# A change to a kernel

A Trainium2 kernel in raw Bass. Each change is traced through the code before it is run; then its result is given, and at the end why.

## The inputs

From the reference program:

~~~python
kernel_name = 'mk_seq_preln_d1_jaxref_r8_a8c573'
_drawn_inputs = setup_inputs
def setup_inputs(seed: int=0):
    np.random.seed(seed)
    _w = jnp.asarray
    def _L0_attn_setup():
        import jax, jax.numpy as jnp
        import numpy as np
        B, T, E, H = (2, 256, 128, 16)
        D = E // H
        key = jax.random.key(seed)
        k = jax.random.split(key, 6)
        return {'x': jax.random.normal(k[0], (B, T, E), dtype=jnp.float32), 'w_att_val': jax.random.normal(k[1], (H, D, D), dtype=jnp.float32) * (6.0 / D) ** 0.5, 'wv_w': jax.random.normal(k[2], (E, E), dtype=jnp.float32) * E ** (-0.5), 'wv_b': jnp.zeros((E,), dtype=jnp.float32), 'out_w': jax.random.normal(k[3], (E, E), dtype=jnp.float32) * E ** (-0.5), 'out_b': jnp.zeros((E,), dtype=jnp.float32)}
    _L0_attn_in = _L0_attn_setup()
    def _L0_ffn_setup():
        import jax, jax.numpy as jnp
        import numpy as np
        B, T, C, E, K, CAP, H = (8, 256, 128, 8, 2, 512, 512)
        key = jax.random.key(seed)
        ks = jax.random.split(key, 6)
        s = 0.02
        return {'x': jax.random.normal(ks[0], (B, T, C), jnp.float32), 'rw1': s * jax.random.normal(ks[1], (C, H), jnp.float32), 'rb1': jnp.zeros((H,), jnp.float32), 'rw2': s * jax.random.normal(ks[2], (H, E), jnp.float32), 'rb2': jnp.zeros((E,), jnp.float32), 'ew1': s * jax.random.normal(ks[3], (E, C, H), jnp.float32), 'eb1': jnp.zeros((E, H), jnp.float32), 'ew2': s * jax.random.normal(ks[4], (E, H, C), jnp.float32), 'eb2': jnp.zeros((E, C), jnp.float32)}
    _L0_ffn_in = _L0_ffn_setup()
    _d = {'L0_attn_x': _L0_attn_in['x'], 'L0_attn_w_att_val': _L0_attn_in['w_att_val'], 'L0_attn_wv_w': _L0_attn_in['wv_w'], 'L0_attn_wv_b': _L0_attn_in['wv_b'], 'L0_attn_out_w': _L0_attn_in['out_w'], 'L0_attn_out_b': _L0_attn_in['out_b'], 'L0_ffn_rw1': _L0_ffn_in['rw1'], 'L0_ffn_rb1': _L0_ffn_in['rb1'], 'L0_ffn_rw2': _L0_ffn_in['rw2'], 'L0_ffn_rb2': _L0_ffn_in['rb2'], 'L0_ffn_ew1': _L0_ffn_in['ew1'], 'L0_ffn_eb1': _L0_ffn_in['eb1'], 'L0_ffn_ew2': _L0_ffn_in['ew2'], 'L0_ffn_eb2': _L0_ffn_in['eb2']}
    _x0 = _d['L0_attn_x']
    _d['L0_attn_x'] = jax.random.normal(jax.random.fold_in(jax.random.key(seed), 1), (8, 512, 128), dtype=_x0.dtype)
    del _x0
    return _d
def setup_inputs(seed=0):
    import zlib
    import numpy as np
    out = dict(_drawn_inputs(seed))
    spreads = {'L0_attn_wv_b': (0.0, 0.1),
     'L0_attn_out_b': (0.0, 0.1),
     'L0_ffn_rb1': (0.0, 0.1),
     'L0_ffn_rb2': (0.0, 0.1),
     'L0_ffn_eb1': (0.0, 0.757),
     'L0_ffn_eb2': (0.0, 0.1)}
    factors = {'L0_ffn_ew1': 2.693}
    for name, (base, spread) in spreads.items():
        noise = np.random.default_rng([zlib.crc32(name.encode()), seed]).standard_normal(out[name].shape)
        drawn = base * np.exp(spread * noise) if base else spread * noise
        out[name] = jnp.asarray(drawn.astype(out[name].dtype))
    for name, factor in factors.items():
        out[name] = (out[name] * factor).astype(out[name].dtype)
    return out
~~~

## The kernel

This version passes the check below. Parts that the changes do not touch are left out, as marked.

~~~python
from contextlib import ExitStack
import concourse.bass as bass
from concourse import mybir
F32 = mybir.dt.float32
BF16 = mybir.dt.bfloat16
I32 = mybir.dt.int32
U32 = mybir.dt.uint32
ALU = mybir.AluOpType
ACT = mybir.ActivationFunctionType
AXIS = mybir.AxisListType
P = 128
NB, T, C = 8, 512, 128
NH, D = 16, 8
TT = T // P
HG = 4
GB = NH // HG
NG = NB * GB
STACK = 64
PARTS = 6
MROW = PARTS * D
NE, CAP, HID = 8, 512, 512
HC = HID // P
NTOK = NB * T
REC = C + 2
RECS = 3
SCALE = float(D) ** -0.5
EPS = 1e-5
DROPPED = float(1 << 20)
SLOTS = 8
VSTEP = 25
UNITS = HG * TT
PAIRS = HG * TT // 2
ACT_BANKS, BANK_ACC, SIDE_BANKS = 3, 3, 4
SMALL = [
# ... lines 35 to 40 left out
SMALL_APART = [
    (1, 6, "rank", "dve", -2, 0), (3, 4, "rank", "dve", -2, 0), (3, 4, "zT", "act", 2, 0), (3, 6, "qv", "act", 2, 0),
]
ROUTE = {(0, 3): (2, 3), (0, 5): (4, 5), (0, 6): (6,), (0, 7): (7,),
         (2, 0): (8,), (2, 1): (9,), (2, 2): (10,), (2, 3): (11,), (2, 5): (12,), (2, 6): (13,),
         (3, 0): (14,), (3, 1): (15,), (3, 2): (16,), (3, 5): (17, 18), (3, 6): (19, 20), (3, 7): (21,)}
ROUTE_APART = {(0, 3): (2, 3), (0, 5): (4, 5, 6, 7), (0, 6): (8, 9, 10), (0, 7): (11, 12, 13),
               (1, 5): (14, 15), (1, 7): (17, 18, 19, 20, 21)}
E_GAP, E_GAP_APART = (2, 4), (1, 1)
def live(i, n):
    return 0 <= i < n
def need(eng, sem, count):
    if count > 0:
        eng.wait_ge(sem, count)
def apart(name, i, part):
    return name == "rank" and i in (NB - 2, NB - 1) or name in ("zT", "qv") and part == 0 and i in (0, 1)
def pieces(b, g):
    if b == NB:
        table = {0: [(3, range(0, 5))], 1: [(3, range(5, 8))]}
    elif b == NB + 1:
        table = {0: [(3, range(0, 8))]}
    else:
        table = {1: [(3, range(0, 2))], 2: [(3, range(2, 5))], 3: [(3, range(5, 8))]}
    return [(behind, rows) for behind, rows in table.get(g, []) if b - behind >= 0]
def small_uses(G, j):
    b, g = G // GB, G % GB
    uses = []
# ... lines 68 to 77 left out
def plain_of(G, j):
    return (G + 1, j + PAIRS - 2) if j < 2 else (G + 2, j - 2)
FIRST, LAST = -2 * GB, NG + 2 * GB
# ... lines 81 to 83 left out
    def turn(key, reader):
        bank = len(side) % SIDE_BANKS
        read[reader] += 1
        side[key] = bank, read[reader], used.get(bank)
        used[bank] = reader, read[reader]
    for G in range(FIRST, LAST):
# ... lines 90 to 101 left out
ACT_TURN, SIDE, LIGHT, READS = turns()
def act_turn(name, i, part=0):
    return ACT_TURN[name, i, part] + 1 if i >= 0 else 0
def max_turn(X, n):
    return SIDE["plain", X, n][1] if X >= 0 else 0
def light_turn(name, i, part=0):
    return LIGHT[name, i, part] if i >= 0 else 0
def light_reads(name, i, part=0):
    return SIDE[name, i, part][1] if i >= 0 else 0
def half(i):
    return i // 2
def build(nc, x, w_att, wv_w, wv_b, out_w, out_b, rw1, rb1, rw2, rb2, ew1, eb1, ew2, eb2, out):
    rec_d = nc.dram_tensor("dispatched_rows", (NE * CAP, REC), F32).ap()
    y_d = nc.dram_tensor("expert_rows", (2 * NTOK, C), F32).ap()
# ... lines 116 to 119 left out
    with ExitStack() as ctx:
        def sb(name, shape, dt=F32):
            return ctx.enter_context(nc.sbuf_tensor(name, shape, dt))
        def sem(name):
            return ctx.enter_context(nc.semaphore(name))
        ident = sb("ident", [P, P])
        identb = sb("identb", [P, P], BF16)
        before = sb("before", [P, P], BF16)
        onesb = sb("onesb", [P, P], BF16)
        w_small = sb("w_small", [P, D])
        w_qv = sb("w_qv", [P, 2, C])
        w_raw = sb("w_raw", [P, 2, C])
        w_out = sb("w_out", [P, C])
        bv_col = sb("bv_col", [P, 1])
        bv_all = sb("bv_all", [P, P])
        bo_raw = sb("bo_raw", [P, C])
        bo_row = sb("bo_row", [P, C])
        b_raw = sb("b_raw", [NE * HC + HC, P])
        b_hid = sb("b_hid", [P, NE * HC + HC])
# ... lines 139 to 157 left out
        ka = [sb(f"ka{i}", [P, 2, TT, 2, STACK], BF16) for i in range(2)]
# ... lines 159 to 167 left out
        x2_all = sb("x2_all", [P, NB, TT, C])
        stat_b = sb("stat_b", [P, TT, 6])
        mv_b = sb("mv_b", [P, TT, 2])
        ln_b = sb("ln_b", [P, 3, TT])
# ... lines 172 to 198 left out
        blank = sb("blank", [P, 1, TT, REC])
# ... lines 200 to 205 left out
        xT = [sb(f"xT{i}", [P, CAP]) for i in range(2)]
        hT = [sb(f"hT{i}", [P, HC, CAP]) for i in range(2)]
        y = q
        f_y = [probs[:, c // 2, 2 * (c % 2):2 * (c % 2) + 2, :].rearrange("p k (t c) -> p k t c", t=TT)
               for c in range(NB)]
        ps = ctx.enter_context(nc.psum_tensor("ps", [P, 8, 512], F32))
        acc = ps[:, BANK_ACC, :]
        def act_bank(name, i, part=0):
            return ps[:, ACT_TURN[name, i, part] % ACT_BANKS, :]
        def side_bank(name, i, part=0):
            return ps[:, BANK_ACC + 1 + SIDE[name, i, part][0], :]
        att_in, raw_in, loaded, small_in = sem("att_in"), sem("raw_in"), sem("loaded"), sem("small_in")
        bias_in = sem("bias_in")
        x0_in, x_rest_in = sem("x0_in"), sem("x_rest_in")
        rec_blank, y_blank = sem("rec_blank"), sem("y_blank")
        rec_out = [sem(f"rec_out{i}") for i in range(RECS)]
        pool_c, dve_c, act_c, pe_c = sem("pool_c"), sem("dve_c"), sem("act_c"), sem("pe_c")
# ... lines 223 to 231 left out
        xbo_done, stat_b_done, y_norm = sem("xbo_done"), sem("stat_b_done"), sem("y_norm")
        gap_done, egap_done, mask_done, route_done = (sem("gap_done"), sem("egap_done"), sem("mask_done"),
                                                      sem("route_done"))
        setup_q, split_q, max_q, ln_q, ln2_q, dest_q = (sem("setup_q"), sem("split_q"), sem("max_q"),
                                                        sem("ln_q"), sem("ln2_q"), sem("dest_q"))
        ln0_q, half_set = sem("ln0_q"), sem("half_set")
        st_q, st2_q, inv_q, route_q = sem("st_q"), sem("st2_q"), sem("inv_q"), sem("route_q")
        gates_done, places_q = sem("gates_done"), sem("places_q")
        den_done, gates_q, lower_out = sem("den_done"), sem("gates_q"), sem("lower_out")
        def two(name):
            return [sem(f"{name}{r}") for r in range(2)]
        w1_in, w2_in, rl_in, y_out = two("w1_in"), two("w2_in"), two("rl_in"), two("y_out")
        xT_full, xT_done = sem("xT_full"), sem("xT_done")
        h_full, h_act, h_dve = sem("h_full"), sem("h_act"), sem("h_dve")
        y_tile, y_full, y_bias, y_done, meta_done = sem("y_tile"), sem("y_full"), sem("y_bias"), sem("y_done"), sem("meta_done")
        f_in, done_out = [[sem(f"f_in{k}{c}") for c in range(NB)] for k in range(2)], sem("done_out")
        f_sum, f_done = sem("f_sum"), sem("f_done")
        def landed(sems, X):
            n = len(sems)
            return sems[X % n], 16 * (X // n + 1)
        block = ctx.enter_context(nc.Block())
        @block.sync
        def _(sp):
            sp.dma_start(x_all[:, 0, :, :], x_in[0]).then_inc(x0_in, 16)
            sp.dma_start(w_small[:, :], w_att.rearrange("h d e -> (h d) e")).then_inc(att_in, 16)
            sp.dma_start(w_raw[:, 0, :], wv_w).then_inc(raw_in, 16)
            sp.dma_start(w_raw[:, 1, :], out_w).then_inc(raw_in, 16)
            sp.dma_start(b_raw[0:NE * HC, :], eb1.rearrange("e (c p) -> (e c) p", p=P)).then_inc(bias_in, 16)
            sp.dma_start(b_raw[NE * HC:NE * HC + HC, :], rb1.rearrange("(c p) -> c p", p=P)).then_inc(bias_in, 16)
            for b in range(1, NB):
                sp.dma_start(x_all[:, b, :, :], x_in[b]).then_inc(x_rest_in, 16)
            def weights_2(e, r):
                sp.dma_start(w2[r][:, :, :], ew2[e].rearrange("(c p) n -> p c n", p=P)).then_inc(w2_in[r], 16)
                sp.dma_start(b2[r][:, :, :], eb2[bass.ds(e, 1), :].rearrange("(a b) c -> a b c", a=1)
                             .broadcast_to([P, 1, C])).then_inc(w2_in[r], 16)
            def stacked(dst):
                return dst[:, :, :].rearrange("p a (t c) -> p (a t) c", c=P)
            def flat(src):
                return src[:, :, :, :, :].rearrange("p a t i c -> p (a t i c)")
            def keys(X):
                sp.wait_ge(split_k_done, X + 1)
                need(sp, act_full, act_turn("exp", X - 4, UNITS - 1))
                sp.dma_start_transpose(stacked(ks[X % 4]), flat(ka[X % 2])).then_inc(kT_in[X % 4], 16)
            def queries(X):
                sp.wait_ge(split_done, X + 1)
                need(sp, dve_full, max_turn(X - 2, UNITS - 1))
                sp.dma_start_transpose(stacked(qs[X % 2]), flat(qa[X % 4])).then_inc(qT_in[X % 2], 16)
            def queries_less_maxima(X):
                sp.wait_ge(m_done, X + 1)
                need(sp, act_full, act_turn("exp", X - 2, UNITS - 1))
                sp.dma_start_transpose(stacked(qm[X % 2]), flat(qa[X % 4])).then_inc(mT_in[X % 2], 16)
            def blanks(n):
                if n < NE // 2:
                    sp.dma_start(rec_d.rearrange("(p e n) r -> p e n r", p=P, n=TT)[:, 2 * n:2 * n + 2, :, :],
                                 blank[:, :, :, :].broadcast_to([P, 2, TT, REC])).then_inc(rec_blank, 16)
                else:
                    for k in range(2):
                        sp.dma_start(y_v[n - NE // 2][:, k, :, :], blank[:, 0, :, 0:C]).then_inc(y_blank, 16)
            for G in range(FIRST, LAST):
                if live(G + 3, NG):
# ... lines 292 to 304 left out
            def rows(e, r):
                need(sp, xT_full, e - 1)
                need(sp, meta_done, e - 1)
                sp.dma_start(rec_l[r][:, :, :], rec_v[NE - 1 - e]).then_inc(rl_in[r], 16)
            def expert(e, r):
                rows(e, r)
                need(sp, h_full, HC * (e - 1))
                sp.dma_start(w1[r][:, :], ew1[e]).then_inc(w1_in[r], 16)
                need(sp, y_bias, 2 * (e - 1))
                weights_2(e, r)
            def rows_in(i, done):
                batches = (NB - 1 - i) // RECS + 1
                return 16 * 2 * TT * batches - (16 * TT * (1 if done else 2) if (NB - 1) % RECS == i else 0)
            for i in range(RECS):
                sp.wait_ge(rec_out[i], rows_in(i, False))
            sp.wait_ge(lower_out, 16 * TT)
            rows(0, 0)
            sp.wait_ge(rec_out[(NB - 1) % RECS], rows_in((NB - 1) % RECS, True))
            rows(1, 1)
            for e in range(2, NE):
                expert(e, e % 2)
            for k in range(2):
                for r in range(2):
                    sp.wait_ge(y_out[r], 16 * TT * (NE // 2 - (r if k == 0 else 0)))
                for c in range(NB):
                    sp.dma_start(f_y[c][:, k, :, :], y_v[c][:, k, :, :]).then_inc(f_in[k][c], 16)
            sp.wait_ge(done_out, 16 * NB)
        @block.tensor
        def _(pe):
            pe.wait_ge(pool_c, 1)
            def raw_weights():
                pe.wait_ge(raw_in, 16 * 2)
                pe.transpose(acc[:, 0:P], w_raw[:, 0, :], ident[:, :])
                pe.transpose(acc[:, P:2 * P], w_raw[:, 1, :], ident[:, :]).then_inc(pe_c, 1)
                pe.wait_ge(act_c, 1)
                pe.wait_ge(pool_c, 2)
            def raw_biases():
                pe.wait_ge(bias_in, 16 * 2)
                pe.transpose(acc[:, 2 * P:2 * P + NE * HC + HC], b_raw[:, :],
                             ident[0:NE * HC + HC, 0:NE * HC + HC]).then_inc(pe_c, 1)
                pe.wait_ge(act_c, 2)
                pe.wait_ge(pool_c, 5)
                pe.matmul(acc[:, 0:C], bv_all[:, :], w_out[:, :], start=True, stop=True).then_inc(pe_c, 1)
                pe.wait_ge(dve_c, 3)
                pe.matmul(acc, blank[:, 0, 0, 0:P], blank[:, 0, :, 0:C], start=True, stop=True)
            def score(G, j, i):
                st, pair = j // 2, j % 2
                if j == 0 and i == 0:
                    pe.wait_ge(*landed(mT_in, G))
                need(pe, act_read, act_turn("exp", G, 2 * j + i) - ACT_BANKS)
                head = slice(STACK * i, STACK * i + STACK)
                pe.matmul(act_bank("exp", G, 2 * j + i), ks[G % 4][head, pair, st * P:(st + 1) * P],
                          qm[G % 2][head, pair, :], start=True, stop=True).then_inc(act_full, 1)
            def bank_free(name, i, part):
                former = SIDE[name, i, part][2]
                if former:
                    reader, number = former
                    pe.wait_ge(dve_read if reader == "max" else light_act if reader == "act" else light_dve, number)
            def plain(X, u, i):
                pair, tt = u // TT, u % TT
                if u == 0 and i == 0:
                    pe.wait_ge(*landed(kT_in, X))
                    pe.wait_ge(*landed(qT_in, X))
                bank_free("plain", X, 2 * u + i)
                head = slice(STACK * i, STACK * i + STACK)
                pe.matmul(side_bank("plain", X, 2 * u + i), qs[X % 2][head, pair, tt * P:(tt + 1) * P],
                          ks[X % 4][head, pair, :], start=True, stop=True).then_inc(dve_full, 1)
            def values(G, st):
                n, b = G % 2, G // GB
                if st == 0:
                    if n == 0:
                        need(pe, av_out, G // 2)
                    pe.wait_ge(light_act, light_reads("qv", G // GB, 1))
                pe.wait_ge(act_read, act_turn("exp", G, HG * st + HG - 1))
                for h in range(HG):
                    at = VSTEP * (HG * (G % GB) + h) + 16 * (1 - n)
                    mm = pe.matmul(acc[32 * h:32 * h + VSTEP, :], va[b % 3][:, st, at:at + VSTEP], probs[:, st, h, :],
                                   start=(n == 0 and st == 0), stop=(n == 1 and st == TT - 1))
                mm.then_inc(av_part, 1)
            def token_transposes(bank, tile):
                for tt in range(TT):
                    mm = pe.transpose(bank[:, tt * P:(tt + 1) * P], tile(tt), ident[:, :])
                return mm
            def small(name, i, part):
# ... lines 389 to 395 left out
                    mm = token_transposes(bank, lambda tt: o_tok[:, tt, :, :].rearrange("p h d -> p (h d)"))
                elif name == "zT":
                    for tt in range(TT):
                        pe.wait_ge(z_done, TT * i + tt + 1)
                        mm = pe.transpose(bank[:, tt * P:(tt + 1) * P], z[i % 2][:, tt, :], ident[:, :])
                elif name == "yT":
                    for tt in range(TT):
                        pe.wait_ge(y_norm, TT * i + tt + 1)
                        mm = pe.transpose(bank[:, tt * P:(tt + 1) * P], rec[i % RECS][:, tt, 0, 0:C], ident[:, :])
                elif name == "qv":
                    pe.wait_ge(light_act, light_reads("zT", i))
                    for n in range(2):
                        tt = 2 * part + n
# ... lines 409 to 419 left out
                elif name == "logT":
                    pe.wait_ge(light_act, light_reads("hid", i, HC - 1))
                    for c in range(HC):
                        mm = pe.matmul(bank[32 * c:32 * c + 32, :], rw2_s[:, c, :], hid[:, c, :],
# ... lines 424 to 460 left out
            def rows_T(e, r):
                pe.wait_ge(rl_in[r], 16 * (half(e) + 1))
                need(pe, xT_done, e - 1)
                for n in range(TT):
                    mm = pe.transpose(ps[:, r, n * P:(n + 1) * P], rec_l[r][:, n, 0:C], ident[:, :])
                mm.then_inc(xT_full, 1)
            def first(e, r, chunks):
                pe.wait_ge(w1_in[r], 16 * (half(e) + 1))
                pe.wait_ge(xT_done, e + 1)
                for c in chunks:
                    need(pe, h_act if c < 2 else h_dve, 2 * (e - 1) + c % 2 + 1)
                    pe.matmul(ps[:, 2 + c, :], w1[r][:, c * P:(c + 1) * P], xT[r][:, :],
                              start=True, stop=True).then_inc(h_full, 1)
            def second(e, r):
                pe.wait_ge(w2_in[r], 32 * (half(e) + 1))
                pe.wait_ge(h_act, 2 * (e + 1))
                pe.wait_ge(h_dve, 2 * (e + 1))
                for n in range(TT):
# ... lines 479 to 486 left out
                    if e == NE - 1 or n % 2:
                        mm.then_inc(full, 1)
            def expert(e, r, last=False):
                first(e, r, (0, 1))
                second(e - 1, 1 - r)
                if not last:
                    rows_T(e + 1, 1 - r)
                first(e, r, (2, 3))
            pe.wait_ge(act_read, len(ACT_TURN))
            pe.wait_ge(dve_read, READS["max"])
            pe.wait_ge(light_act, READS["act"])
            pe.wait_ge(light_dve, READS["dve"])
            pe.wait_ge(av_out, NG // 2)
            rows_T(0, 0)
            first(0, 0, range(HC))
            rows_T(1, 1)
            expert(1, 1)
            for e in range(2, NE - 1):
                expert(e, e % 2)
            expert(NE - 1, 1, last=True)
            second(NE - 1, 1)
        @block.scalar
        def _(act):
            act.dma_start(bv_col[:, :], wv_b.rearrange("(c a) -> c a", a=1)).then_inc(small_in, 16)
            act.dma_start(bo_raw[:, :], out_b.rearrange("(a c) -> a c", a=1).broadcast_to([P, C]))\
               .then_inc(small_in, 16)
            act.dma_start(rw1_s[:, :], rw1).then_inc(loaded, 16)
            act.dma_start(rb2_row[:, :], rb2.rearrange("(a c) -> a c", a=1).broadcast_to([P, NE]))\
               .then_inc(loaded, 16)
            def raw_weights():
                act.wait_ge(pe_c, 1)
                act.activation(w_qv[:, 1, :], acc[:, 0:P], ACT.Copy)
                act.activation(w_out[:, :], acc[:, P:2 * P], ACT.Copy).then_inc(act_c, 1)
            def raw_biases():
                act.wait_ge(pe_c, 2)
                act.activation(b_hid[:, :], acc[:, 2 * P:2 * P + NE * HC + HC], ACT.Copy).then_inc(act_c, 1)
                act.wait_ge(act_c, 2)
            def exps(G, j):
                st, pair = j // 2, j % 2
                need(act, av_part, TT * (G - 1) + st + 1)
                for i in range(2):
                    act.wait_ge(act_full, act_turn("exp", G, 2 * j + i))
                    act.activation(probs[:, st, 2 * pair + i, :], act_bank("exp", G, 2 * j + i),
                                   ACT.Exp, scale=SCALE).then_inc(act_read, 1)
# ... lines 531 to 562 left out
            for G in range(FIRST, LAST):
                for j in range(SLOTS):
# ... lines 565 to 570 left out
                    if j == 1 and G % 2 == 0 and live(G - 1, NG):
                        act.wait_ge(av_part, TT * G)
                        need(act, light_full, light_turn("avT", G // 2 - 2))
                        act.activation(av[:, :], acc, ACT.Copy).then_inc(av_out, 1)
                    for name, reader, i, part in small_uses(G, j):
                        if reader == "act":
# ... lines 577 to 581 left out
            def expert(e, r):
                act.wait_ge(xT_full, e + 1)
                act.activation(xT[r][:, :], ps[:, r, :], ACT.Copy).then_inc(xT_done, 1)
                need(act, y_full, 2 * (e - 1))
                for c in range(2):
                    act.wait_ge(h_full, HC * e + c + 1)
                    act.activation(hT[r][:, c, :], ps[:, 2 + c, :], ACT.Relu,
                                   bias=b_hid[:, bass.ds(HC * e + c, 1)]).then_inc(h_act, 1)
            for e in range(NE):
                expert(e, e % 2)
# ... lines 592 to 594 left out
        @block.vector
        def _(v):
            for i in range(4):
                v.memset(qa[i][:, :, :, :, MROW:STACK], 0.0)
            for i in range(2):
                v.memset(ka[i][:, :, :, :, MROW + 2:STACK], 0.0)
                ins = v.memset(ka[i][:, :, :, :, MROW:MROW + 2], 1.0)
            ins.then_inc(dve_c, 1)
            def statistics(src, stat, tiles, q):
                for tt in tiles:
                    v.bn_stats(stat[:, tt, :], src[:, tt, :]).then_inc(q, 1)
            def gather(stat, mv, q, i, ready):
                for tt in range(TT):
                    v.wait_ge(q, TT * i + tt + 1)
                    a = v.bn_aggr(mv[:, tt, :], stat[:, tt, :])
                a.then_inc(ready, 1)
# ... lines 611 to 616 left out
            for tt in range(TT):
                v.tensor_scalar(z[0][:, tt, :], x_all[:, 0, tt, :], mv_a[:, 0, tt, 0:1], ln_a[:, 1, 0, tt:tt + 1],
                                ALU.subtract, ALU.mult).then_inc(z_done, 1)
            for i in range(3):
                v.memset(va[i][:, :, 0:16], 0.0)
                for t in range(TT):
                    heads = va[i][:, t, 16:].rearrange("p (h c) -> p h c", c=VSTEP)
                    v.memset(heads[:, :, D + 1:VSTEP], 0.0)
                    ins = v.memset(heads[:, :, D:D + 1], 1.0)
            ins.then_inc(dve_c, 1)
            v.wait_ge(x_rest_in, 16 * (NB - 1))
            for b in range(1, NB):
                statistics(x_all[:, b, :, :], stat_a[:, b, :, :], range(TT), st_q)
            for b in range(1, NB):
                gather(stat_a[:, b, :, :], mv_a[:, b, :, :], st_q, b, stat_a_done)
            v.wait_ge(pe_c, 3)
            v.wait_ge(small_in, 16 * 2)
            v.tensor_tensor(bo_row[:, :], acc[:, 0:C], bo_raw[:, :], ALU.add).then_inc(dve_c, 1)
            def read_heads(n):
                b, part = n // 2, n % 2
                t4 = side_bank("avT", n).rearrange("p (t h q c) -> p t q h c", t=TT, h=HG, q=2)
                need(v, light_dve, light_reads("avT", n - 1))
                v.wait_ge(light_full, light_turn("avT", n))
                v.reciprocal(inv_sum[:, :, :, :].rearrange("p t (q h) c -> p t q (h c)", q=2), t4[:, :, :, :, D])\
                    .then_inc(inv_q, 1)
                v.wait_ge(inv_q, n + 1)
                if part == 0:
                    need(v, light_full, light_turn("oT", b - 1))
                for q in range(2):
                    at = 2 * HG * part + HG * q
                    ins = v.tensor_tensor(o_tok[:, :, at:at + HG, :], t4[:, :, q, :, 0:D],
                                          inv_sum[:, :, HG * q:HG * q + HG, :].broadcast_to([P, TT, HG, D]), ALU.mult)
                ins.then_inc(light_dve, 1)
            def read_out(b):
                v.wait_ge(xbo_done, b + 1)
                v.wait_ge(light_full, light_turn("out", b))
                v.tensor_tensor(x2_all[:, b, :, :].rearrange("p t c -> p (t c)"), side_bank("out", b),
                                x_bo[:, :, :].rearrange("p t c -> p (t c)"), ALU.add).then_inc(light_dve, 1)
            def normalise_last(k):
                r = rec[k % RECS]
                v.wait_ge(rec_out[k % RECS], 16 * 2 * TT * (k // RECS))
                v.wait_ge(stat_b_done, k + 1)
                v.wait_ge(ln2_q, 3 * k + 2)
                for tt in range(TT):
                    v.tensor_scalar(r[:, tt, :, 0:C], x2_all[:, k, tt:tt + 1, :].broadcast_to([P, 2, C]),
                                    mv_b[:, tt, 0:1], ln_b[:, 1, tt:tt + 1], ALU.subtract, ALU.mult)\
                     .then_inc(y_norm, 1)
            def route(i, h):
                by_pool = i < NB - 2
                n = 13 * i + (18 - 13) * (i == NB - 1)
                n += (0, 0, 0, 1, 2, 3, 4, 5, 6, 7, 8, 9, 10, 12, 12, 13, 13, 14, 15, 16, 17, 18)[h]
                def step(ins):
                    nonlocal n
                    n += 1
                    ins.then_inc(route_q, 1)
                def last():
                    v.wait_ge(route_q, n)
                def largest(k):
                    step(v.tensor_reduce(top[:, k, :, :], logits[:, :, :], AXIS.X, ALU.max))
                def at_largest(k):
                    step(v.tensor_tensor(tmp[:, :, :], logits[:, :, :], top[:, k, :, :].broadcast_to([P, TT, NE]),
                                         ALU.is_equal))
                def numbered(k):
                    step(v.tensor_tensor(tmp[:, :, :], tmp[:, :, :], falling[:, :, :].broadcast_to([P, TT, NE]),
                                         ALU.mult))
                def first_place(k):
                    step(v.tensor_reduce(pick[:, k, :, :], tmp[:, :, :], AXIS.X, ALU.max))
                def one_hot(k, dst):
                    step(v.tensor_tensor(dst, falling[:, :, :].broadcast_to([P, TT, NE]),
                                         pick[:, k, :, :].broadcast_to([P, TT, NE]), ALU.is_equal))
# ... lines 687 to 775 left out
            def maximum(X, u):
                pair, tt = u // TT, u % TT
                if u == 0:
                    need(v, m_done, X - 1)
                for i in range(2):
                    v.wait_ge(dve_full, max_turn(X, 2 * u + i))
                    v.tensor_reduce(neg_max[X % 2][:, pair, tt, i, :], side_bank("plain", X, 2 * u + i), AXIS.X,
                                    ALU.max, negate=True).then_inc(dve_read, 1)
# ... lines 784 to 819 left out
            def routing_of(e, r):
                v.wait_ge(rl_in[r], 16 * (half(e) + 1))
                need(v, y_out[r], 16 * TT * half(e))
                v.tensor_copy(meta[r][:, :, :].bitcast(I32), rec_l[r][:, :, C:C + 2].bitcast(I32))\
                 .then_inc(meta_done, 1)
            def expert(e, r):
                routing_of(e, r)
                need(v, y_full, 2 * (e - 1))
                for c in range(2, HC):
                    v.wait_ge(h_full, HC * e + c + 1)
                    v.tensor_scalar(hT[r][:, c, :], ps[:, 2 + c, :], b_hid[:, bass.ds(HC * e + c, 1)], 0.0,
                                    ALU.add, ALU.max).then_inc(h_dve, 1)
            def weigh(e, r):
                need(v, y_out[r], 16 * TT * half(e))
                v.wait_ge(meta_done, e + 1)
                for h in range(2):
                    tiles = slice(2 * h, 2 * h + 2)
                    v.wait_ge(y_full, 2 * e + h + 1)
                    v.tensor_tensor(yb[r][:, tiles, :], ps[:, 6 + h, 0:2 * C].rearrange("p (t c) -> p t c", t=2),
                                    b2[r][:, :, :].broadcast_to([P, 2, C]), ALU.add).then_inc(y_bias, 1)
                    v.wait_ge(y_bias, 2 * e + h + 1)
                    for n in range(2 * h, 2 * h + 2):
                        v.tensor_tensor(y[r][:, n, :], yb[r][:, n, :],
                                        meta[r][:, n, 0:1].broadcast_to([P, C]), ALU.mult).then_inc(y_done, 1)
            def weigh_last(e, r):
                need(v, y_out[r], 16 * TT * half(e))
                v.wait_ge(meta_done, e + 1)
                for n in range(TT):
                    v.wait_ge(y_tile, n + 1)
                    v.tensor_tensor(yb[r][:, n, :], ps[:, 2 + n, 0:C], b2[r][:, 0, :], ALU.add).then_inc(y_bias, 1)
                    v.wait_ge(y_bias, 2 * e + n + 1)
                    v.tensor_tensor(y[r][:, n, :], yb[r][:, n, :],
                                    meta[r][:, n, 0:1].broadcast_to([P, C]), ALU.mult).then_inc(y_done, 1)
# ... lines 853 to 867 left out
        def _(pool):
            steps = 0
            def finished(ins):
                nonlocal steps
                steps += 1
                ins.then_inc(setup_q, 1)
                pool.wait_ge(setup_q, steps)
# ... lines 875 to 919 left out
                def by_pair(tile):
                    return tile.rearrange("p a t i d -> p a t (i d)")
                def by_head(tile):
                    return tile.rearrange("p a t i d -> p (a t i) d")
                def repeated(tile, times):
                    return by_head(tile).rearrange("p n (s d) -> p n s d", s=1)                        .broadcast_to([P, TT * HG, times, D])
# ... lines 926 to 934 left out
            def split_keys(X):
                b, i = X // GB, X % GB
                if X >= 2:
                    pool.wait_ge(*landed(kT_in, X - 2))
                pool.wait_ge(z_done, TT * (b + 1))
                whole = z[b % 2][:, :, :].rearrange("p t (a c) -> p a t c", c=2 * D)[:, 2 * i:2 * i + 2, :, :]
                split(X, 0, whole, ka[X % 2], slice(3, 6), slice(0, 2), 2, split_k_done)
            def split_queries(X):
                b, i = X // GB, X % GB
                if X >= 4:
                    pool.wait_ge(*landed(mT_in, X - 4))
                pool.memset(qa[X % 4][:, :, :, :, MROW:MROW + 2], 0.0)
                pool.wait_ge(light_act, light_reads("qv", b, 1))
                whole = q[b % 2][:, :, :].rearrange("p t (a c) -> p a t c", c=2 * D)[:, 2 * i:2 * i + 2, :, :]
                split(X, 1, whole, qa[X % 4], slice(0, 5, 2), slice(1, 4, 2), 5, split_done)
            def maxima(X):
                m, into = neg_max[X % 2], qa[X % 4]
                pool.wait_ge(*landed(qT_in, X))
                pool.wait_ge(dve_read, max_turn(X, UNITS - 1))
                pool.tensor_scalar(into[:, :, :, :, MROW:MROW + 1], m[:, :, :, :, :], 1.0, 0.0, ALU.mult, ALU.add)                    .then_inc(max_q, 1)
                pool.wait_ge(max_q, X + 1)
                pool.tensor_tensor(into[:, :, :, :, MROW + 1:MROW + 2], m[:, :, :, :, :],
                                   into[:, :, :, :, MROW:MROW + 1], ALU.subtract).then_inc(m_done, 1)
            def scales(mv, ln, halves, sem_q, i):
                pool.tensor_scalar(ln(0), mv(1), 1.0, EPS, ALU.mult, ALU.add).then_inc(sem_q, 1)
                pool.tensor_scalar(ln(2), mv(0), -1.0, 0.0, ALU.mult, ALU.add).then_inc(sem_q, 1)
                pool.wait_ge(sem_q, 3 * i + 2)
                pool.tensor_tensor(ln(1), ln(0), halves, ALU.pow).then_inc(sem_q, 1)
                pool.wait_ge(sem_q, 3 * i + 3)
            def scales_in(batches, i):
                pool.wait_ge(stat_a_done, batches.stop)
                scales(lambda n: mv_a[:, batches, :, n], lambda n: ln_a[:, n, batches, :], neg_half[:, batches, :],
                       ln_q, i)
            def normalise_in(b):
                need(pool, split_k_done, GB * (b - 1))
                need(pool, light_full, light_turn("zT", b - 2))
                for tt in range(TT):
                    pool.tensor_scalar(z[b % 2][:, tt, :], x_all[:, b, tt, :], ln_a[:, 2, b, tt:tt + 1],
                                       ln_a[:, 1, b, tt:tt + 1], ALU.add, ALU.mult).then_inc(z_done, 1)
            def normalise_sum(k):
# ... lines 975 to 984 left out
                for tt in range(TT if k < NB - 1 else 0):
                    pool.tensor_scalar(r[:, tt, :, 0:C], x2_all[:, k, tt:tt + 1, :].broadcast_to([P, 2, C]),
                                       ln_b[:, 2, tt:tt + 1], ln_b[:, 1, tt:tt + 1], ALU.add, ALU.mult)                        .then_inc(y_norm, 1)
            def gates(k):
                pool.wait_ge(mask_done, k + 1)
                pool.tensor_tensor(share[:, 0, :], pick[:, 0, :, 0], pick[:, 1, :, 0], ALU.subtract)
                pool.tensor_tensor(share[:, 1, :], pick[:, 1, :, 0], pick[:, 0, :, 0], ALU.subtract)\
                    .then_inc(gates_q, 1)
                pool.wait_ge(gates_q, 5 * k + 1)
                pool.tensor_scalar(other[:, :, :], share[:, :, :], 0.0, 1.0, ALU.is_lt, ALU.mult).then_inc(gates_q, 1)
                pool.tensor_scalar(share[:, :, :], share[:, :, :], 0.0, 1.0, ALU.is_gt, ALU.mult).then_inc(gates_q, 1)
                pool.wait_ge(gates_q, 5 * k + 3)
                pool.wait_ge(egap_done, k + 1)
                pool.tensor_tensor(other[:, :, :], other[:, :, :],
                                   e_gap[:, :].rearrange("p (a t) -> p a t", a=1).broadcast_to([P, 2, TT]), ALU.mult)\
                    .then_inc(gates_q, 1)
                pool.wait_ge(gates_q, 5 * k + 4)
                pool.tensor_tensor(share[:, :, :], share[:, :, :], other[:, :, :], ALU.add).then_inc(gates_q, 1)
                pool.wait_ge(gates_q, 5 * k + 5)
                pool.wait_ge(den_done, k + 1)
                pool.tensor_tensor(rec[k % RECS][:, :, :, C].rearrange("p t c -> p c t"), share[:, :, :],
                                   den[:, :].rearrange("p (a t) -> p a t", a=1).broadcast_to([P, 2, TT]), ALU.mult)\
                    .then_inc(gates_done, 1)
                pool.tensor_scalar(rec[k % RECS][:, :, :, C + 1].bitcast(I32), dest[:, :, :], 1.0, 0.0,
                                   ALU.mult, ALU.add).then_inc(dest_q, 1)
                pool.wait_ge(dest_q, 2 * k + 1)
                pool.tensor_scalar(dest[:, :, :], dest[:, :, :], 1.0, float(T), ALU.mult, ALU.add).then_inc(dest_q, 1)
                pool.wait_ge(dest_q, 2 * k + 2)
                pool.wait_ge(gates_done, k + 1)
            def work_out_places(k):
                def last(n):
                    pool.wait_ge(places_q, 8 * k + n)
# ... lines 1017 to 1022 left out
                pool.tensor_tensor(taken[:, 0, :], ranks_s[:, TT * NE:(TT + 1) * NE], taken[:, 0, :], ALU.add)
                pool.tensor_tensor(over[:, :, :], pos[:, :, :], end, ALU.subtract).then_inc(places_q, 1)
                last(2)
                pool.tensor_scalar(over[:, :, :], over[:, :, :], 0.0, DROPPED, ALU.is_ge, ALU.mult)\
# ... lines 1027 to 1030 left out
                pool.tensor_tensor(slot_e[:, :, :, :], chosen[:, :, :, :],
                                   addr[:, :, :, :].broadcast_to([P, 2, TT, NE]), ALU.mult).then_inc(places_q, 1)
                last(5)
                pool.tensor_tensor(half_e[:, :, :, :], slot_e[:, :, :, 0:4], slot_e[:, :, :, 4:8], ALU.add)\
# ... lines 1035 to 1039 left out
                pool.tensor_tensor(slot_f[:, :, :, :], half_e[:, :, :, 0:1], half_e[:, :, :, 1:2], ALU.add)\
                    .then_inc(places_q, 1)
                last(8)
                need(pool, rec_out[k % RECS], 16 * 2 * TT * (k // RECS))
                pool.tensor_scalar(slot[k % RECS][:, :, :, :], slot_f[:, :, :, :], 1.0, 0.0, ALU.mult, ALU.add)\
                    .then_inc(route_done, 1)
            def dispatch_last(k, c):
                pool.wait_ge(route_done, k + 1)
                for tt in range(TT):
                    pool.indirect_dma_start(
                        out=rec_d[0:(NE - c) * CAP, :], out_offset=bass.IndirectOffsetOnAxis(
                            ap=slot[k % RECS][:, c, tt, :].bitcast(U32), axis=0),
                        in_=rec[k % RECS][:, tt, c, :], in_offset=None, bounds_check=(NE - c) * CAP - 1,
                        oob_is_err=False).then_inc(rec_out[k % RECS] if c else lower_out, 16)
            def dispatch(k, rows):
                pool.wait_ge(route_done, k + 1)
                pool.wait_ge(rec_blank, 16 * (NE // 2))
                for n in rows:
                    tt, c = n // 2, n % 2
                    pool.indirect_dma_start(
                        out=rec_d, out_offset=bass.IndirectOffsetOnAxis(
                            ap=slot[k % RECS][:, c, tt, :].bitcast(U32), axis=0),
                        in_=rec[k % RECS][:, tt, c, :], in_offset=None, bounds_check=NE * CAP - 1,
                        oob_is_err=False).then_inc(rec_out[k % RECS], 16)
            def add_bias(b):
                need(pool, light_dve, light_reads("out", b - 1))
                pool.tensor_tensor(x_bo[:, :, :], x_all[:, b, :, :],
                                   bo_row[:, :].rearrange("p (a c) -> p a c", a=1).broadcast_to([P, TT, C]),
                                   ALU.add).then_inc(xbo_done, 1)
            for G in range(FIRST, LAST):
# ... lines 1070 to 1083 left out
                if g == 3 and live(b, NB):
                    if b == 0:
                        pool.wait_ge(dve_c, 3)
                    add_bias(b)
                if live(b - 3, NB - 2) and g == 0:
                    work_out_places(b - 3)
                for behind, rows in pieces(b, g):
                    dispatch(b - behind, rows)
                if live(b - 2, NB) and g == 3:
                    gates(b - 2)
            dispatch_last(NB - 1, 0)
            dispatch_last(NB - 1, 1)
            def scatter(e, r):
                for n in range(TT):
                    pool.wait_ge(y_done, TT * e + n + 1)
                    pool.indirect_dma_start(
                        out=y_d, out_offset=bass.IndirectOffsetOnAxis(
                            ap=meta[r][:, n, 1:2].bitcast(U32), axis=0),
                        in_=y[r][:, n, :], in_offset=None, bounds_check=2 * NTOK - 1,
                        oob_is_err=False).then_inc(y_out[r], 16)
            pool.wait_ge(y_blank, 16 * 2 * NB)
            for e in range(NE):
                scatter(e, e % 2)
_INS = ['L0_attn_x', 'L0_attn_w_att_val', 'L0_attn_wv_w', 'L0_attn_wv_b', 'L0_attn_out_w', 'L0_attn_out_b',
        'L0_ffn_rw1', 'L0_ffn_rb1', 'L0_ffn_rw2', 'L0_ffn_rb2', 'L0_ffn_ew1', 'L0_ffn_eb1', 'L0_ffn_ew2',
        'L0_ffn_eb2']
_OUTS = [((NB, T, C), 'float32')]
def kernel(**inputs):
# ... lines 1112 to 1117 left out
    for name in _INS:
        a = _np.ascontiguousarray(inputs[name])
        arrays[f"in_{name}_dram"] = a
        args.append(nc.dram_tensor(f"in_{name}_dram", a.shape, _mybir.dt.from_np(a.dtype), kind="ExternalInput").ap())
    for i, (shape, dtype) in enumerate(_OUTS):
        dt = _mybir.dt.from_np(_np.dtype(dtype))
        args.append(nc.dram_tensor(f"out_{i}_dram", shape, dt, kind="ExternalOutput").ap())
# ... lines 1125 to 1129 left out
~~~

## The check

Each version is built for the chip and then run in the instruction-level simulator with its race detector on. The run must end, and the outputs must be finite and agree with the reference within bounds. A version can fail by a data race, a semaphore race, a deadlock, NaN or inf, wrong values, a read of memory that it has not written, or a refusal by the build. The simulator fills memory that was never written with NaN and refuses most reads of bytes that still belong to an earlier tile.

## Change 1, to the kernel above

~~~diff
--- before.py
+++ after.py
@@ -58,7 +58,7 @@
     if b == NB:
         table = {0: [(3, range(0, 5))], 1: [(3, range(5, 8))]}
     elif b == NB + 1:
-        table = {0: [(3, range(0, 8))]}
+        table = {0: [(3, (0, 2, 4, 6, 1, 3))]}
     else:
         table = {1: [(3, range(0, 2))], 2: [(3, range(2, 5))], 3: [(3, range(5, 8))]}
     return [(behind, rows) for behind, rows in table.get(g, []) if b - behind >= 0]
@@ -209,7 +209,7 @@
         f_y = [probs[:, c // 2, 2 * (c % 2):2 * (c % 2) + 2, :].rearrange("p k (t c) -> p k t c", t=TT)
                for c in range(NB)]
         ps = ctx.enter_context(nc.psum_tensor("ps", [P, 8, 512], F32))
-        acc = ps[:, BANK_ACC, :]
+        acc, raw = ps[:, BANK_ACC, :], ps[:, 0, :]
         def act_bank(name, i, part=0):
             return ps[:, ACT_TURN[name, i, part] % ACT_BANKS, :]
         def side_bank(name, i, part=0):
@@ -237,7 +237,8 @@
         ln0_q, half_set = sem("ln0_q"), sem("half_set")
         st_q, st2_q, inv_q, route_q = sem("st_q"), sem("st2_q"), sem("inv_q"), sem("route_q")
         gates_done, places_q = sem("gates_done"), sem("places_q")
-        den_done, gates_q, lower_out = sem("den_done"), sem("gates_q"), sem("lower_out")
+        den_done, gates_q, lower_out, higher_out = (sem("den_done"), sem("gates_q"), sem("lower_out"),
+                                                   sem("higher_out"))
         def two(name):
             return [sem(f"{name}{r}") for r in range(2)]
         w1_in, w2_in, rl_in, y_out = two("w1_in"), two("w2_in"), two("rl_in"), two("y_out")
@@ -312,14 +313,14 @@
                 sp.dma_start(w1[r][:, :], ew1[e]).then_inc(w1_in[r], 16)
                 need(sp, y_bias, 2 * (e - 1))
                 weights_2(e, r)
-            def rows_in(i, done):
-                batches = (NB - 1 - i) // RECS + 1
-                return 16 * 2 * TT * batches - (16 * TT * (1 if done else 2) if (NB - 1) % RECS == i else 0)
+            def rows_in(i):
+                batches = len(range(i, NB - 1, RECS))
+                return 16 * (2 * TT * batches - (2 if (NB - 2) % RECS == i else 0))
             for i in range(RECS):
-                sp.wait_ge(rec_out[i], rows_in(i, False))
+                sp.wait_ge(rec_out[i], rows_in(i))
             sp.wait_ge(lower_out, 16 * TT)
             rows(0, 0)
-            sp.wait_ge(rec_out[(NB - 1) % RECS], rows_in((NB - 1) % RECS, True))
+            sp.wait_ge(higher_out, 16 * (TT + 2))
             rows(1, 1)
             for e in range(2, NE):
                 expert(e, e % 2)
@@ -331,25 +332,30 @@
             sp.wait_ge(done_out, 16 * NB)
         @block.tensor
         def _(pe):
+            def keep_warm(bank, n):
+                for _ in range(n):
+                    pe.matmul(bank[:, 0:P], ident[:, :], ident[:, :], start=True, stop=True)
             pe.wait_ge(pool_c, 1)
+            keep_warm(ps[:, 1, :], 14)
             def raw_weights():
                 pe.wait_ge(raw_in, 16 * 2)
-                pe.transpose(acc[:, 0:P], w_raw[:, 0, :], ident[:, :])
-                pe.transpose(acc[:, P:2 * P], w_raw[:, 1, :], ident[:, :]).then_inc(pe_c, 1)
+                pe.transpose(raw[:, 0:P], w_raw[:, 0, :], ident[:, :])
+                pe.transpose(raw[:, P:2 * P], w_raw[:, 1, :], ident[:, :]).then_inc(pe_c, 1)
                 pe.wait_ge(act_c, 1)
                 pe.wait_ge(pool_c, 2)
             def raw_biases():
                 pe.wait_ge(bias_in, 16 * 2)
-                pe.transpose(acc[:, 2 * P:2 * P + NE * HC + HC], b_raw[:, :],
+                pe.wait_ge(act_c, 2)
+                pe.transpose(raw[:, 2 * P:2 * P + NE * HC + HC], b_raw[:, :],
                              ident[0:NE * HC + HC, 0:NE * HC + HC]).then_inc(pe_c, 1)
-                pe.wait_ge(act_c, 2)
+                pe.wait_ge(act_c, 3)
                 pe.wait_ge(pool_c, 5)
-                pe.matmul(acc[:, 0:C], bv_all[:, :], w_out[:, :], start=True, stop=True).then_inc(pe_c, 1)
-                pe.wait_ge(dve_c, 3)
-                pe.matmul(acc, blank[:, 0, 0, 0:P], blank[:, 0, :, 0:C], start=True, stop=True)
+                pe.matmul(raw[:, 0:C], bv_all[:, :], w_out[:, :], start=True, stop=True).then_inc(pe_c, 1)
             def score(G, j, i):
                 st, pair = j // 2, j % 2
                 if j == 0 and i == 0:
+                    if G == 0:
+                        pe.wait_ge(dve_c, 3)
                     pe.wait_ge(*landed(mT_in, G))
                 need(pe, act_read, act_turn("exp", G, 2 * j + i) - ACT_BANKS)
                 head = slice(STACK * i, STACK * i + STACK)
@@ -399,6 +405,8 @@
                         pe.wait_ge(z_done, TT * i + tt + 1)
                         mm = pe.transpose(bank[:, tt * P:(tt + 1) * P], z[i % 2][:, tt, :], ident[:, :])
                 elif name == "yT":
+                    if i == NB - 1:
+                        keep_warm(acc, 15)
                     for tt in range(TT):
                         pe.wait_ge(y_norm, TT * i + tt + 1)
                         mm = pe.transpose(bank[:, tt * P:(tt + 1) * P], rec[i % RECS][:, tt, 0, 0:C], ident[:, :])
@@ -497,6 +505,7 @@
             pe.wait_ge(light_act, READS["act"])
             pe.wait_ge(light_dve, READS["dve"])
             pe.wait_ge(av_out, NG // 2)
+            keep_warm(acc, 44)
             rows_T(0, 0)
             first(0, 0, range(HC))
             rows_T(1, 1)
@@ -515,12 +524,12 @@
                .then_inc(loaded, 16)
             def raw_weights():
                 act.wait_ge(pe_c, 1)
-                act.activation(w_qv[:, 1, :], acc[:, 0:P], ACT.Copy)
-                act.activation(w_out[:, :], acc[:, P:2 * P], ACT.Copy).then_inc(act_c, 1)
+                act.activation(w_qv[:, 1, :], raw[:, 0:P], ACT.Copy).then_inc(act_c, 1)
+                act.activation(w_out[:, :], raw[:, P:2 * P], ACT.Copy).then_inc(act_c, 1)
             def raw_biases():
                 act.wait_ge(pe_c, 2)
-                act.activation(b_hid[:, :], acc[:, 2 * P:2 * P + NE * HC + HC], ACT.Copy).then_inc(act_c, 1)
-                act.wait_ge(act_c, 2)
+                act.activation(b_hid[:, :], raw[:, 2 * P:2 * P + NE * HC + HC], ACT.Copy).then_inc(act_c, 1)
+                act.wait_ge(act_c, 3)
             def exps(G, j):
                 st, pair = j // 2, j % 2
                 need(act, av_part, TT * (G - 1) + st + 1)
@@ -598,8 +607,8 @@
                 v.memset(qa[i][:, :, :, :, MROW:STACK], 0.0)
             for i in range(2):
                 v.memset(ka[i][:, :, :, :, MROW + 2:STACK], 0.0)
-                ins = v.memset(ka[i][:, :, :, :, MROW:MROW + 2], 1.0)
-            ins.then_inc(dve_c, 1)
+                v.memset(ka[i][:, :, :, :, MROW:MROW + 2], 1.0)
+            v.memset(acc, 0.0).then_inc(dve_c, 1)
             def statistics(src, stat, tiles, q):
                 for tt in tiles:
                     v.bn_stats(stat[:, tt, :], src[:, tt, :]).then_inc(q, 1)
@@ -631,7 +640,7 @@
                 gather(stat_a[:, b, :, :], mv_a[:, b, :, :], st_q, b, stat_a_done)
             v.wait_ge(pe_c, 3)
             v.wait_ge(small_in, 16 * 2)
-            v.tensor_tensor(bo_row[:, :], acc[:, 0:C], bo_raw[:, :], ALU.add).then_inc(dve_c, 1)
+            v.tensor_tensor(bo_row[:, :], raw[:, 0:C], bo_raw[:, :], ALU.add).then_inc(dve_c, 1)
             def read_heads(n):
                 b, part = n // 2, n % 2
                 t4 = side_bank("avT", n).rearrange("p (t h q c) -> p t q h c", t=TT, h=HG, q=2)
@@ -658,9 +667,10 @@
                 v.wait_ge(stat_b_done, k + 1)
                 v.wait_ge(ln2_q, 3 * k + 2)
                 for tt in range(TT):
-                    v.tensor_scalar(r[:, tt, :, 0:C], x2_all[:, k, tt:tt + 1, :].broadcast_to([P, 2, C]),
-                                    mv_b[:, tt, 0:1], ln_b[:, 1, tt:tt + 1], ALU.subtract, ALU.mult)\
-                     .then_inc(y_norm, 1)
+                    v.tensor_scalar(r[:, tt, 0, 0:C], x2_all[:, k, tt, :], mv_b[:, tt, 0:1], ln_b[:, 1, tt:tt + 1],
+                                    ALU.subtract, ALU.mult).then_inc(y_norm, 1)
+                v.wait_ge(y_norm, TT * (k + 1))
+                v.tensor_copy(r[:, :, 1, 0:C], r[:, :, 0, 0:C])
             def route(i, h):
                 by_pool = i < NB - 2
                 n = 13 * i + (18 - 13) * (i == NB - 1)
@@ -1043,14 +1053,14 @@
                 need(pool, rec_out[k % RECS], 16 * 2 * TT * (k // RECS))
                 pool.tensor_scalar(slot[k % RECS][:, :, :, :], slot_f[:, :, :, :], 1.0, 0.0, ALU.mult, ALU.add)\
                     .then_inc(route_done, 1)
-            def dispatch_last(k, c):
+            def dispatch_last(k, c, tiles, done):
                 pool.wait_ge(route_done, k + 1)
-                for tt in range(TT):
+                for tt in tiles:
                     pool.indirect_dma_start(
                         out=rec_d[0:(NE - c) * CAP, :], out_offset=bass.IndirectOffsetOnAxis(
                             ap=slot[k % RECS][:, c, tt, :].bitcast(U32), axis=0),
                         in_=rec[k % RECS][:, tt, c, :], in_offset=None, bounds_check=(NE - c) * CAP - 1,
-                        oob_is_err=False).then_inc(rec_out[k % RECS] if c else lower_out, 16)
+                        oob_is_err=False).then_inc(done, 16)
             def dispatch(k, rows):
                 pool.wait_ge(route_done, k + 1)
                 pool.wait_ge(rec_blank, 16 * (NE // 2))
@@ -1091,8 +1101,9 @@
                     dispatch(b - behind, rows)
                 if live(b - 2, NB) and g == 3:
                     gates(b - 2)
-            dispatch_last(NB - 1, 0)
-            dispatch_last(NB - 1, 1)
+            dispatch_last(NB - 1, 0, range(TT), lower_out)
+            dispatch_last(NB - 2, 1, range(2, TT), higher_out)
+            dispatch_last(NB - 1, 1, range(TT), higher_out)
             def scatter(e, r):
                 for n in range(TT):
                     pool.wait_ge(y_done, TT * e + n + 1)
~~~

### Trace

1. Hunks in order.
- `pieces`: at b = 9, k = 6 sends rows (0,2,4,6,1,3); n = 5 and 7 are dropped there.
- `raw` = PSUM bank 0; `acc` stays bank 3.
- New semaphore `higher_out`.
- `rows_in(i)` and the SP waits are recounted.
- `keep_warm` is added: 14 matmuls to bank 1, 15 and 44 to `acc`.
- Raw transposes, the bias matmul and their readers move to bank 0. The `act_c` counts go from 2 to 3. The `dve_c` wait moves to the first `score`.
- The zeroing matmul on `acc` becomes a Vector memset.
- `normalise_last` writes copy 0, then uses `tensor_copy` for copy 1.
- `dispatch_last` takes tiles and a semaphore, and is called three times.

2. Are all rows of batch 6 sent once? `tt, c = n // 2, n % 2`: 0,2,4,6 are c=0 for tt 0..3; 1,3 are c=1 for tt 0,1. `dispatch_last(NB - 2, 1, range(2, TT), higher_out)` sends c=1 for tt 2,3. All eight are covered.

3. Do the counts match? `rec_out[0]` gets k=0 (8), k=3 (8) and k=6 (6), 22 DMAs = 352. `rows_in(0)`: range(0,7,3) has 3 members, 16*(24-2) = 352. `rec_out[1]` gets k=1,4: 256, and range(1,7,3) gives 2 batches, 256. `rec_out[2]` gets k=2,5: 256, equal. `lower_out` gets 4*16 = 64. `higher_out` gets 2+4 = 6 DMAs = 96 = 16*(TT+2). Each of these final waits is at the full total, so partial engine increments cannot meet it early. The reuse waits remain: k=6 needs 256 on `rec_out[0]` from k=0,3, and k=7 needs 256 on `rec_out[1]` from k=1,4. They hold.

4. Does the bound `(NE - c) * CAP - 1` lose a record of batch 6? For c=1 it is 3583, so block 7 is refused. Block 7 is read with `rec_v[NE - 1 - e]` at e=0, so it belongs to expert 0. In `gates`, record 0 takes share 1 when pick 0 exceeds pick 1, otherwise `e_gap`. `pick` numbers come from `falling`, so record 0 is the lower-numbered expert and record 1 is at least expert 1, in block 6 or below. `gates` runs the same for every k. The slot arithmetic of `route` for k=6 is partly left out, but its weights and slots must share this order. No record is lost.

5. Can SP read block 7 while higher records are in flight? `rows(0, 0)` follows the three `rec_out` waits and `lower_out`; outstanding are only c=1 scatters into `rec_d[0:3584]`, disjoint from rows 3584..4095. `rows(1, 1)` follows `higher_out` 96. The former code would have needed all of k=6 in `rec_out[0]`; the moved two carry the narrow destination, so this closes.

6. Are batch 6's late scatters reading stable sources? `rec[0]` and `slot[0]` would next be used by k=9, which does not exist. `route_done` >= 7 is waited, `gates(6)` ran at b=8, and `rec_blank` was waited in earlier dispatches. Whether any later tile shares their bytes is in lines left out.

7. `normalise_last(7)`: the four `tensor_scalar` writes raise `y_norm` from 28 to 32. `v.wait_ge(y_norm, TT * (k + 1))` waits for 32, the full total, before the copy reads copy 0, so the same-engine read after write is guarded. Shapes are [P,128] per tile and [P,4,128] on both sides of the copy.

8. The copy has no increment. Who orders it before `dispatch_last(7, 1)`? Pool waits for `route_done` 8. Pool's `work_out_places` stops at `live(b - 3, NB - 2)`, so for k=7 Vector must raise it, after logits that depend on `y_norm` 29..32 through yT. That Vector instruction therefore follows the copy in program order; the Trainium skill gives the Vector queue as strict FIFO. Its completion increment covers the copy. The raising line is left out, but any earlier place would deadlock. `gates(7)` writes only columns C and C+1, disjoint from 0:C.

9. Early `keep_warm(ps[:, 1, :], 14)`: it follows `pool_c` 1, the wait that also covers `ident` for the transposes. Fp32 operands, 128 output columns, one bank. Bank 1 is next written by PE itself and is read only after a later matmul's increment. Harmless.

10. Bank 0 during setup. PE transposes two weights, `pe_c` 1. ACT copies, raising `act_c` to 1 then 2. PE passes at 1, but the bias transpose into the same bank waits `act_c` 2, so ACT's `w_out` copy has ended. `pe_c` 2, ACT copies `b_hid`, `act_c` 3. PE waits 3 and overwrites columns 0:128, whose reads ended; `w_out` is complete. `pe_c` 3 releases Vector's `bo_row` read.

11. May PE write bank 0 before Vector has read it, now that the wait is gone? Small work uses side banks 4 to 7: `light_reads` indexes `SIDE` for zT and qv, and `side_bank` adds `BANK_ACC + 1`. `turns` is partly left out, but `act_bank` is visibly used for "exp" only. The first exp write is `score(0,0,0)`, which now does `pe.wait_ge(dve_c, 3)`. Vector raises `dve_c` once each by the acc memset, the `va` memsets and `bo_row`, so 3 is the total. The `bo_row` wait needs `pe_c` 3, raised before any score. No cycle appears.

12. The acc memset. `values` writes partitions 32h..32h+24 and ACT copies all of `acc`, so rows 25..31 need contents. The memset supplies zeros on all 512 columns, fp32, legal for Vector in PSUM. It precedes `values`, which follows scores gated on `dve_c` 3. Are accumulate bits a danger? Each head owns a quadrant and its first matmul has `start=(n == 0 and st == 0)`, clearing its own quadrant, so seed bits do not matter. Nothing else writes bank 3 in setup.

13. `keep_warm(acc, 15)` stands ahead of the `y_norm` wait. Can ACT still be reading `acc`? yT(7) depends on out(7), oT(7) and avT(15), all earlier on PE; avT(15) transposes `av`, produced by the last `av` copy. Its wait in `small` is left out, yet that data use requires `av_out` 16, and oT(7) additionally depends on Vector's read of avT(15). All `values` are issued by then and nobody reads `acc` later.

14. `keep_warm(acc, 44)` follows `pe.wait_ge(av_out, NG // 2)`. Expert work later reuses bank 3 through `ps[:, 2 + c, :]` with c=1 and start set, on PE in order. One extra semaphore is small against the 256 on the core, of which some are reserved.

15. Weighing: the counts, banks and orders examined close. The riskiest new access is PE's first score in bank 0 against Vector's `bo_row` read, closed by `pe.wait_ge(dve_c, 3)`. Next is the unsignalled `tensor_copy`, closed by the later Vector `route_done`. Remaining doubt lies in left-out lines: `act_c` waiters, slot order and tile sharing. The forecast is a pass.

Verdict before the run: it passes the check (chance of passing: 83 in 100).

### Result

The version passed the check. It also gave the right result on a Trainium2 chip.

## Why change 1 passed

A near version failed with a data race:

~~~text
PsumBankConflict: PSUM bank conflict (core 0): PE WRITE(ps) and the earlier Activation READ(ps) both use PSUM bank 0, partitions 0-31, and nothing orders them: the earlier instruction is Activation instruction #7 and engine PE is only synchronized with Activation instructions through #6.
Prior Instruction I-4415 : ACT Activation out=[dt.float32@w_out_set:[[128, 128], [1, 128]]] in=[dt.float32@ps_set+128:[[4096, 128], [1, 128]], 0, 1, 0] func=ActivationFunctionType.Copy  update:S[act_c]++1
[cut]
~~~

From that version to this one:

~~~diff
--- before.py
+++ after.py
@@ -346,4 +346,5 @@
             def raw_biases():
                 pe.wait_ge(bias_in, 16 * 2)
+                pe.wait_ge(act_c, 2)
                 pe.transpose(raw[:, 2 * P:2 * P + NE * HC + HC], b_raw[:, :],
                              ident[0:NE * HC + HC, 0:NE * HC + HC]).then_inc(pe_c, 1)
~~~

The weakest place is PSUM bank 0 during setup. In `raw_weights`, Activation now increments `act_c` after each copy: 1 after `w_qv`, 2 after `w_out`. PE leaves its own `raw_weights` at `pe.wait_ge(act_c, 1)`, when the read of `raw[:, P:2 * P]` into `w_out` may still be running.

The next PE write there is the `b_raw` transpose into columns 256 onward. It is held by `pe.wait_ge(act_c, 2)`, the line the near version lacks. Its message names the `w_out` copy (`w_out_set`, reading `ps_set+128`) as Activation instruction #7 and says PE is synchronized only through #6, likely the `w_qv` copy. The message's PE instruction is cut off, so the `b_raw` transpose is the likely partner.

Columns 128 to 255 and 256 onward are disjoint, but the PSUM skill page sets the rule: two engines must not touch one bank and 32-partition quadrant at once, whatever the columns. The message applies the same rule.

The kernel before the change was protected by having one increment, after `w_out`, so its `pe.wait_ge(act_c, 1)` covered both reads.

Later uses of bank 0 are ordered too: `act_c` 3 before the bias matmul, `dve_c` 3 before the first score.

The trace in hindsight. The forecast was right. Step 10 decided it: `act_c` 1 after `w_qv`, 2 after `w_out`, and the transpose held at 2. The near run confirms step 10's reason; the pass and the chip run agree with the counts 352, 256, 256, 64 and 96 of step 3. Steps 4, 6, 8, 11 and 13 leaned on left-out lines of `route`, `small`, `turns` or tile sharing. Step 8 also took the `tensor_copy` without an increment as covered by a later Vector increment. The pass shows the checker accepts the order, and the chip gave the right result in the run made.

To carry over. When one semaphore increment is split so that a consumer can pass after the first of two PSUM reads, check that the next write to that bank by another engine waits for the last read, even where the columns are disjoint.
